# A change to a kernel

A Trainium2 kernel in Tile for eight cores. Each change is traced through the code before it is run; then its result is given, and at the end why.

## The reference

~~~python
import numpy as np
import jax
import jax.numpy as jnp
def _softmax(x, axis=-1):
    return jax.nn.softmax(x, axis=axis)
def _gelu(x):
    return jax.nn.gelu(x, approximate=True)
def _silu(x):
    return jax.nn.silu(x)
def _sigmoid(x):
    return jax.nn.sigmoid(x)
def _layernorm(x, axis=-1, eps=1e-05):
    m = jnp.mean(x, axis=axis, keepdims=True)
    v = jnp.var(x, axis=axis, keepdims=True)
    return (x - m) / jnp.sqrt(v + eps)
def _scatter_add(tgt, idx, src, axis=0):
    return tgt.at[idx].add(src)
def _segment_sum(src, seg, n):
    return jax.ops.segment_sum(src, seg, n)
kernel_name = 'mk_adj_preln_d2_adj_r2_31dd20'
def setup_float32(seed: int=0):
    np.random.seed(seed)
    _w = jnp.asarray
    def _rec_inputs():
        import jax
        import jax.numpy as jnp
        _gk = jax.random.key(0)
        x = 0.0001732 + 1 * jax.random.normal(jax.random.fold_in(_gk, 1), (5120, 64), jnp.float32)
        _a = jax.random.bernoulli(jax.random.fold_in(_gk, 2), 0.003125, (5120, 5120))
        _af = _a.astype(jnp.float32)
        _af = _af * jax.random.uniform(jax.random.fold_in(_gk, 3), (5120, 5120), jnp.float32, 0.05, 0.02)
        adj = _af
        return (x, adj)
    x, adj = _rec_inputs()
    def _L0_gnn_setup():
        import jax, jax.numpy as jnp
        import numpy as np
        N_USERS = 2048
        N_ITEMS = 3072
        EMB = 64
        LN_EPS = 1e-05
        key = jax.random.key(0)
        ks = jax.random.split(key, 10)
        N = N_USERS + N_ITEMS
        ego = jax.random.normal(ks[0], (N, EMB), jnp.float32)
        adj = (jax.random.uniform(ks[1], (N, N), jnp.float32) < 0.01).astype(jnp.float32) * 0.02
        xav = float(np.sqrt(6.0 / (EMB + EMB)))
        W_u = jax.random.uniform(ks[2], (EMB, EMB), jnp.float32, -xav, xav)
        W_i = jax.random.uniform(ks[3], (EMB, EMB), jnp.float32, -xav, xav)
        diag_u = jax.random.uniform(ks[4], (N_USERS,), jnp.float32, 0.99, 1.01)
        diag_i = jax.random.uniform(ks[5], (N_ITEMS,), jnp.float32, 0.99, 1.01)
        par_u = jax.random.uniform(ks[6], (2,), jnp.float32, 0.0, 0.99)
        par_i = jax.random.uniform(ks[7], (2,), jnp.float32, 0.0, 0.99)
        ln_gamma = jnp.ones((EMB,), jnp.float32)
        ln_beta = jnp.zeros((EMB,), jnp.float32)
        return {'ego_embeddings': ego, 'adj': adj, 'W_u': W_u, 'diag_u': diag_u, 'par_u': par_u, 'W_i': W_i, 'diag_i': diag_i, 'par_i': par_i, 'ln_gamma': ln_gamma, 'ln_beta': ln_beta}
    _L0_gnn_all = _L0_gnn_setup()
    _L0_gnn_in = {k: v for k, v in _L0_gnn_all.items() if k in ('W_u', 'diag_u', 'par_u', 'W_i', 'diag_i', 'par_i', 'ln_gamma', 'ln_beta')}
    del _L0_gnn_all
    def _L1_gnn_setup():
        import jax, jax.numpy as jnp
        import numpy as np
        N, IN_F, OUT_F, K = (8192, 64, 64, 4)
        key = jax.random.key(0)
        k1, k2, k3 = jax.random.split(key, 3)
        x = jax.random.normal(k1, (N, IN_F), dtype=jnp.float32)
        L_scaled = jax.random.normal(k2, (N, N), dtype=jnp.float32) / np.sqrt(N)
        fan_in, fan_out = (K * IN_F, OUT_F)
        bound = np.sqrt(6.0 / (fan_in + fan_out))
        weight = jax.random.uniform(k3, (K, IN_F, OUT_F), dtype=jnp.float32, minval=-bound, maxval=bound)
        bias = jnp.zeros((OUT_F,), dtype=jnp.float32)
        return {'x': x, 'L_scaled': L_scaled, 'weight': weight, 'bias': bias}
    _L1_gnn_all = _L1_gnn_setup()
    _L1_gnn_in = {k: v for k, v in _L1_gnn_all.items() if k in ('weight', 'bias')}
    del _L1_gnn_all
    return {'x': x, 'adj': adj, 'L0_gnn_W_u': _L0_gnn_in['W_u'], 'L0_gnn_diag_u': _L0_gnn_in['diag_u'], 'L0_gnn_par_u': _L0_gnn_in['par_u'], 'L0_gnn_W_i': _L0_gnn_in['W_i'], 'L0_gnn_diag_i': _L0_gnn_in['diag_i'], 'L0_gnn_par_i': _L0_gnn_in['par_i'], 'L0_gnn_ln_gamma': _L0_gnn_in['ln_gamma'], 'L0_gnn_ln_beta': _L0_gnn_in['ln_beta'], 'L1_gnn_weight': _L1_gnn_in['weight'], 'L1_gnn_bias': _L1_gnn_in['bias']}
def reference_float32(x, adj, L0_gnn_W_u, L0_gnn_diag_u, L0_gnn_par_u, L0_gnn_W_i, L0_gnn_diag_i, L0_gnn_par_i, L0_gnn_ln_gamma, L0_gnn_ln_beta, L1_gnn_weight, L1_gnn_bias):
    import jax
    import jax.numpy as jnp
    def _L0_gnn_ref(ego_embeddings, adj, W_u, diag_u, par_u, W_i, diag_i, par_i, ln_gamma, ln_beta):
        import jax, jax.numpy as jnp
        import numpy as np
        N_USERS = 2048
        N_ITEMS = 3072
        EMB = 64
        LN_EPS = 1e-05
        nu = diag_u.shape[0]
        res = ego_embeddings
        ego_u = ego_embeddings[:nu]
        ego_i = ego_embeddings[nu:]
        u = par_u[0] * par_u[1] * (diag_u[:, None] * ego_u @ W_u) + ego_u
        i = par_i[0] * par_i[1] * (diag_i[:, None] * ego_i @ W_i) + ego_i
        e = jnp.concatenate([u, i], axis=0)
        h = adj @ (adj.T @ e)
        mu = jnp.mean(h, axis=-1, keepdims=True)
        var = jnp.var(h, axis=-1, keepdims=True)
        out = (h - mu) * jax.lax.rsqrt(var + LN_EPS) * ln_gamma + ln_beta + res
        return out
    def _L1_gnn_ref(x, L_scaled, weight, bias):
        import jax, jax.numpy as jnp
        import numpy as np
        N, IN_F, OUT_F, K = (8192, 64, 64, 4)
        Tx_prev2 = x
        Tx_prev1 = L_scaled @ x
        out = Tx_prev2 @ weight[0]
        if K > 1:
            out = out + Tx_prev1 @ weight[1]
        for k in range(2, K):
            Tx_curr = 2.0 * (L_scaled @ Tx_prev1) - Tx_prev2
            out = out + Tx_curr @ weight[k]
            Tx_prev2, Tx_prev1 = (Tx_prev1, Tx_curr)
        return out + bias
    h = jnp.maximum(_layernorm(x, axis=-1), 0.0)
    x = x + _L0_gnn_ref(h, adj, L0_gnn_W_u, L0_gnn_diag_u, L0_gnn_par_u, L0_gnn_W_i, L0_gnn_diag_i, L0_gnn_par_i, L0_gnn_ln_gamma, L0_gnn_ln_beta)
    h = jnp.maximum(_layernorm(x, axis=-1), 0.0)
    x = x + _L1_gnn_ref(h, adj, L1_gnn_weight, L1_gnn_bias)
    return x
_drawn_inputs = setup_float32
def setup_float32(seed=0):
    import zlib
    import numpy as np
    out = dict(_drawn_inputs(seed))
    spreads = {'L0_gnn_ln_gamma': (1.0, 0.2), 'L0_gnn_ln_beta': (0.0, 0.1), 'L1_gnn_bias': (0.0, 0.1)}
    factors = {}
    for name, (base, spread) in spreads.items():
        noise = np.random.default_rng([zlib.crc32(name.encode()), seed]).standard_normal(out[name].shape)
        drawn = base * np.exp(spread * noise) if base else spread * noise
        out[name] = jnp.asarray(drawn.astype(out[name].dtype))
    for name, factor in factors.items():
        out[name] = (out[name] * factor).astype(out[name].dtype)
    return out
def setup_inputs():
    return {k: jnp.asarray(v).astype(jnp.bfloat16) for k, v in setup_float32(0).items()}
def reference(**inputs):
    out = reference_float32(**{k: v.astype(jnp.float32) for k, v in inputs.items()})
    return jax.tree.map(lambda v: v.astype(jnp.bfloat16), out)
~~~

## The kernel

This version passes the check below.

~~~python
from concourse import bass, mybir
from concourse.masks import make_identity
F32 = mybir.dt.float32
BF16 = mybir.dt.bfloat16
AF = mybir.ActivationFunctionType
ALU = mybir.AluOpType
ET = mybir.EngineType
EPS = 1e-5
GROUPS = [list(range(8))]
ROWS8 = ("core_a", "core_b", "hbm")
def input_shard_spec():
    return {"adj": (ROWS8, None), "x": (ROWS8, None)}
def kernel(tc, ins, outs):
    nc = tc.nc
    adj, x, out = ins["adj"], ins["x"], outs[0]
    with (
        tc.sbuf_pool(name="sb", bufs=1) as sb,
        tc.sbuf_pool(name="wk", bufs=3) as wk,
        tc.psum_pool(name="ps", bufs=1) as ps,
    ):
        def bank(k, shape, dt=F32):
            return ps.tile(shape, dt, name=f"bank{k}", tag=f"b{k}")
        trecv = [sb.tile([128, 8, 64], BF16, name=f"trecv{q}") for q in range(5)]
        tfull = [sb.tile([128, 8, 64], BF16, name=f"tfull{q}") for q in range(5)]
        zf = [[sb.tile([128, 8, 64], BF16, name=f"zf{s}_{i}") for i in range(5)] for s in range(3)]
        of = [sb.tile([32, 8, 4, 64], BF16, name=f"of{r}") for r in range(5)]
        shared = [t[:] for t in trecv + tfull + zf[0] + zf[1] + zf[2] + of]
        idb = sb.tile([128, 128], BF16, name="idb")
        x_sb = sb.tile([128, 5, 64], BF16, name="x_sb")
        wui = sb.tile([128, 64], BF16, name="wui")
        dcat = sb.tile([40, 128], BF16, name="dcat")
        par = sb.tile([128, 2, 2], BF16, name="par")
        gam = sb.tile([128, 64], BF16, name="gam")
        bet = sb.tile([128, 64], BF16, name="bet")
        bia = sb.tile([128, 64], BF16, name="bia")
        wl = sb.tile([64, 4, 64], BF16, name="wl")
        w1 = ins["L1_gnn_weight"]
        nat = [[sb.tile([128, 1024], BF16, name=f"nat{q}_{i}")[:] for i in range(5)] for q in range(5)]
        loads = []
        def load(q, i):
            dma = nc.sync.dma_start(out=nat[q][i], in_=adj[i * 128:(i + 1) * 128, q * 1024:(q + 1) * 1024])
            if len(loads) >= 3:
                info = mybir.DependencyInfo(mybir.DependencyClass.Sync, mybir.DependencyReason.DATA)
                tc.add_manual_dep(dma.ins, loads[max(len(loads) - 4, 0)].ins.name, info, reason="short queue of loads")
            loads.append(dma)
        with tc.manual_schedule(engines={ET.SP, ET.Activation, ET.DVE, ET.Pool}):
            nc.vector.memset(idb[:], 0.0)
            warm = sb.tile([128, 512], BF16, name="warm")
            nc.vector.memset(warm[:], 0.0)
            eps = sb.tile([128, 1], F32, name="eps")
            nc.vector.memset(eps[:], EPS)
            kind = sb.tile([128, 40], BF16, name="kind")
            nc.vector.memset(kind[:], 0.0)
            nc.vector.memset(kind[0:64, 0:16], 1.0)
            nc.vector.memset(kind[64:128, 16:40], 1.0)
            user = sb.tile([128, 40], F32, name="user")
            nc.vector.memset(user[:, 0:16], 1.0)
            nc.vector.memset(user[:, 16:40], 0.0)
            cv = nc.vector.partition_id()
            early = sb.tile([128, 1], BF16, name="early")
            nc.vector.tensor_copy(out=early[:], in_=warm[:, bass.ds(cv, 1)])
            make_identity(nc, idb[:], nomemset=True)
            nc.gpsimd.dma_start(out=wui[0:64, :], in_=ins["L0_gnn_W_u"][:, :])
            nc.gpsimd.dma_start(out=wui[64:128, :], in_=ins["L0_gnn_W_i"][:, :])
            nc.gpsimd.dma_start(out=dcat[16:40, :], in_=ins["L0_gnn_diag_i"][:].rearrange("(m p) -> m p", p=128))
            root = sb.tile([128, 1], F32, name="root")
            nc.scalar.activation(root[:], eps[:], AF.Sqrt)
            nc.sync.dma_start(out=x_sb[:], in_=x[:, :].rearrange("(i p) f -> p i f", p=128))
            load(0, 0)
            load(0, 1)
            nc.sync.dma_start(out=par[:, 0, :], in_=ins["L0_gnn_par_u"][:].partition_broadcast(128))
            nc.sync.dma_start(out=par[:, 1, :], in_=ins["L0_gnn_par_i"][:].partition_broadcast(128))
            load(0, 2)
            nc.sync.dma_start(out=dcat[0:16, :], in_=ins["L0_gnn_diag_u"][:].rearrange("(m p) -> m p", p=128))
            load(0, 3)
            load(0, 4)
            for q in range(1, 5):
                for i in range(5):
                    load(q, i)
            nc.sync.dma_start(out=bet[:], in_=ins["L0_gnn_ln_beta"][:].partition_broadcast(128))
            nc.sync.dma_start(out=gam[:], in_=ins["L0_gnn_ln_gamma"][:].partition_broadcast(128))
            nc.sync.dma_start(out=wl[:], in_=w1.rearrange("k i o -> i k o"))
            nc.sync.dma_start(out=bia[:], in_=ins["L1_gnn_bias"][:].partition_broadcast(128))
        with (
            tc.collective(replica_groups=GROUPS, shared_outs=shared, sems=21) as cc,
            tc.manual_schedule(engines={ET.PE, ET.DVE, ET.Activation, ET.Pool}),
        ):
            sems = iter(cc.sems)
            def sender(dsts):
                s, left, total = next(sems), list(dsts), [0]
                def send(dst, src, **pat):
                    total[0] += cc.remote_dma_broadcast_einops(dst, src, remote_sem=s, **pat)
                    left.pop()
                    if not left:
                        cc.wait_inc(s, total[0], acquire=list(dsts))
                return send
            def senders(tiles, *sizes):
                out, k = [], 0
                for n in sizes:
                    out += [sender([t[:] for t in tiles[k:k + n]])] * n
                    k += n
                return out
            send_t = senders(trecv, 1, 1, 2, 1)
            send_f = senders(tfull, 1, 1, 2, 1)
            send_z = [senders(zf[0], 1, 1, 1, 1, 1), senders(zf[1], 1, 2, 2), senders(zf[2], 3, 2)]
            send_o = senders(of, 2, 2, 1)
            AG = dict(repeat="R p f -> S p R f")
            wp = bank(7, [128, 512])
            for _ in range(6):
                nc.tensor.matmul(wp[:], lhsT=warm[:, 0:128], rhs=warm[:], start=True, stop=True)
            at = {}
            ntr = [0]
            class Transposes:
                def __init__(self, k, to=None):
                    self.q, self.r = k // 5, k % 5
                    self.pt = bank(2 + ntr[0] % 3 if to is None else to, [128, 8, 128], BF16)
                    ntr[0] += 1
                def part(self, ds):
                    for d in ds:
                        nc.tensor.transpose(self.pt[:, d, :], nat[self.q][self.r][:, d * 128:(d + 1) * 128], idb[:])
                def copy(self, eng):
                    dst = at[self.q, self.r] = sb.tile([128, 8, 128], BF16, name=f"at{self.q}_{self.r}")
                    if eng == "a":
                        nc.scalar.copy(
                            out=dst[:].rearrange("p d n -> p (d n)").bitcast(F32),
                            in_=self.pt[:].rearrange("p d n -> p (d n)").bitcast(F32),
                        )
                    else:
                        nc.vector.tensor_copy(out=dst[:], in_=self.pt[:])
            def transposes(k, eng, evacuate=True, to=None):
                tr = Transposes(k, to)
                tr.part(range(8))
                if not evacuate:
                    return lambda: tr.copy(eng)
                tr.copy(eng)
            mv = sb.tile([128, 5, 2], F32, name="mv0")
            st = sb.tile([128, 5, 6], F32, name="st0")
            xr = [sb.tile([128, 2, 64], BF16, name=f"xr{i}") for i in range(5)]
            rs = sb.tile([128, 5], F32, name="rs0")
            cf = sb.tile([128, 2], F32, name="cf")
            cfd = sb.tile([128, 1], F32, name="cfd")
            cfr = sb.tile([128, 5], F32, name="cfr")
            sc = sb.tile([128, 5], F32, name="sc")
            hbs = [sb.tile([128, 64], BF16, name=f"hb{i}") for i in range(5)]
            et = [sb.tile([128, 64], BF16, name=f"e{i}") for i in range(5)]
            e = [t[:] for t in et]
            TILES = (range(0, 2), range(2, 5))
            hT = [sb.tile([128, len(g), 128], BF16, name=f"hT{k}") for k, g in enumerate(TILES)]
            hTp = [bank(5 + k, [128, len(g), 128], BF16) for k, g in enumerate(TILES)]
            hwp = {}
            def e_center(k):
                for i in TILES[k]:
                    nc.vector.bn_stats(st[:, i, :], x_sb[:, i, :])
                for i in TILES[k]:
                    nc.vector.bn_aggr(mv[:, i, :], st[:, i, :])
                for i in TILES[k]:
                    nc.vector.tensor_scalar(
                        out=xr[i][:], in0=x_sb[:, i, :].unsqueeze(1).to_broadcast([128, 2, 64]), scalar1=mv[:, i, 0:1], scalar2=0.0,
                        op0=ALU.subtract, op1=ALU.max,
                    )
            def e_transpose(k):
                for j, i in enumerate(TILES[k]):
                    nc.tensor.transpose(hTp[k][:, j, :], xr[i][:].rearrange("p a f -> p (a f)"), idb[:])
            def e_evacuate(k):
                nc.scalar.copy(out=hT[k][:].bitcast(F32), in_=hTp[k][:].bitcast(F32))
            def e_weight(k):
                hwp[k] = bank(7 - 2 * k, [128, len(TILES[k]), 64])
                for j, i in enumerate(TILES[k]):
                    nc.tensor.matmul(hwp[k][:, j, :], lhsT=hT[k][:, j, :], rhs=wk5[:, i, :], start=True, stop=True)
            def e_add(k):
                for j, i in enumerate(TILES[k]):
                    nc.vector.scalar_tensor_tensor(
                        out=e[i], in0=hwp[k][:, j, :], scalar=sc[:, i:i + 1], in1=hbs[i][:],
                        op0=ALU.mult, op1=ALU.add,
                    )
            wk5 = sb.tile([128, 5, 64], BF16, name="wk5")
            dT = bank(1, [128, 40], BF16)
            tb, tps = {}, {}
            def tpart(k):
                q, r = k // 5, k % 5
                if r == 0:
                    tps[q] = bank(q % 2, [128, 8, 64])
                for d in range(8):
                    nc.tensor.matmul(
                        tps[q][:, d, :], lhsT=nat[q][r][:, d * 128:(d + 1) * 128], rhs=e[r],
                        start=(r == 0 and d == 0), stop=(r == 4), skip_group_check=True,
                    )
                if r == 4:
                    tb[q] = sb.tile([128, 8, 64], BF16, name=f"tb{q}")
                    nc.scalar.copy(out=tb[q][:], in_=tps[q][:])
            e_center(0)
            copy0 = transposes(0, "a", evacuate=False)
            e_transpose(0)
            e_center(1)
            nc.scalar.activation(rs[:], mv[:, :, 1], AF.Sqrt, bias=eps[:], scale=1.0)
            e_evacuate(0)
            copy0()
            copy1 = transposes(1, "a", evacuate=False)
            e_transpose(1)
            e_evacuate(1)
            copy1()
            nc.vector.reciprocal(rs[:], rs[:])
            for i in range(5):
                nc.gpsimd.tensor_tensor(
                    out=hbs[i][:], in0=xr[i][:, 0, :], in1=rs[:, i:i + 1].to_broadcast([128, 64]), op=ALU.mult
                )
            nc.vector.tensor_tensor(out=cf[:], in0=par[:, :, 0], in1=par[:, :, 1], op=ALU.mult)
            nc.vector.tensor_tensor(out=cfd[:], in0=cf[:, 0:1], in1=cf[:, 1:2], op=ALU.subtract)
            nc.vector.tensor_scalar(
                out=cfr[:], in0=user[:, bass.ds(cv * 5, 5)], scalar1=cfd[:], scalar2=cf[:, 1:2], op0=ALU.mult, op1=ALU.add
            )
            for k, g in enumerate(TILES):
                n, to = len(g), slice(g[0], g[-1] + 1)
                nc.vector.tensor_tensor(
                    out=wk5[:, to, :], in0=wui[:].unsqueeze(1).to_broadcast([128, n, 64]),
                    in1=kind[:, bass.ds(cv * 5 + g[0], n)].unsqueeze(2).to_broadcast([128, n, 64]), op=ALU.mult,
                )
                if k == 0:
                    nc.vector.tensor_tensor(out=cfr[:], in0=cfr[:], in1=rs[:], op=ALU.mult)
            nc.tensor.transpose(dT[:], dcat[:], idb[0:40, 0:40])
            nc.vector.tensor_tensor(out=sc[:], in0=dT[:, bass.ds(cv * 5, 5)], in1=cfr[:], op=ALU.mult)
            transposes(2, "a")
            e_weight(0)
            e_weight(1)
            e_add(0)
            e_add(1)
            transposes(3, "a")
            tpart(0)
            tpart(1)
            tpart(2)
            tpart(3)
            base = sb.tile([128, 5, 64], F32, name="base")
            gamn = sb.tile([128, 64], F32, name="gamn")
            mb = sb.tile([128, 5], F32, name="mb")
            wst = sb.tile([128, 4, 64], BF16, name="wst")
            nc.vector.memset(wst[64:128, :, :], 0.0)
            def norm_constants():
                nc.vector.scalar_tensor_tensor(
                    out=base[:], in0=base[:], scalar=-1.0, in1=bet[:].unsqueeze(1).to_broadcast([128, 5, 64]),
                    op0=ALU.mult, op1=ALU.subtract,
                )
                nc.scalar.activation(gamn[:], gam[:], AF.Copy, scale=-1.0)
                nc.vector.tensor_reduce(out=mb[:], in_=base[:], op=ALU.add, axis=mybir.AxisListType.X)
                nc.vector.tensor_scalar(out=mb[:], in0=mb[:], scalar1=1.0 / 64, scalar2=None, op0=ALU.mult)
            def cheb_constants():
                nc.scalar.activation(wst[0:64, 0, :], wl[:, 3, :], AF.Copy, scale=-4.0)
                nc.scalar.activation(wst[0:64, 1, :], wl[:, 2, :], AF.Copy, scale=-2.0)
                nc.vector.scalar_tensor_tensor(
                    out=wst[0:64, 2, :], in0=wl[:, 3, :], scalar=3.0, in1=wl[:, 1, :], op0=ALU.mult, op1=ALU.subtract
                )
                nc.vector.tensor_tensor(out=wst[0:64, 3, :], in0=wl[:, 2, :], in1=wl[:, 0, :], op=ALU.subtract)
            def tsend(q):
                send_t[q](trecv[q][:], tb[q][:], rearrange="R p S f -> S p R f")
            tms = [sb.tile([128, 64], BF16, name=f"tm{q}") for q in range(5)]
            def tfsend(q):
                send_f[q](tfull[q][:], tms[q][:], **AG)
            def tsum(q, send=True):
                with nc.allow_low_precision("sum in fp32, result used as bf16"):
                    nc.vector.tensor_reduce(
                        out=tms[q][:], in_=trecv[q][:].rearrange("p s f -> p f s"), op=ALU.add,
                        axis=mybir.AxisListType.X,
                    )
                if send:
                    tfsend(q)
            def tsum_pe(q):
                pt = bank((7, 1)[q % 2], [128, 64])
                for d in range(8):
                    nc.tensor.matmul(pt[:], lhsT=idb[:], rhs=trecv[q][:, d, :], start=d == 0, stop=d == 7)
                nc.vector.tensor_copy(out=tms[q][:], in_=pt[:])
                tfsend(q)
            HB = [5, 6, 2, 3, 4]
            hps = {}
            def hcell(q, r):
                if r not in hps:
                    hps[r] = bank(HB[r], [128, 64])
                for d in range(8):
                    nc.tensor.matmul(
                        hps[r][:], lhsT=at[q, r][:, d, :], rhs=tfull[q][:, d, :],
                        start=(q == 0 and d == 0), stop=(q == 4 and d == 7),
                    )
            transposes(4, "a")
            tpart(4)
            for i in range(5):
                nc.gpsimd.tensor_tensor(out=base[:, i, :], in0=x_sb[:, i, :], in1=hbs[i][:], op=ALU.add)
            for k in range(5, 20):
                tpart(k)
                transposes(k, "av"[k % 2])
            late = sb.tile([128, 1], BF16, name="late")
            tpart(20)
            transposes(20, "a")
            tpart(21)
            nc.gpsimd.tensor_copy(out=late[:], in_=nat[4][1][:, 0:1])
            for q in range(4):
                tsend(q)
            tsum(0)
            tpart(22)
            transposes(21, "a")
            tpart(23)
            tr22 = Transposes(22)
            tr22.part(range(0, 4))
            tpart(24)
            tsend(4)
            tsum(1)
            tr22.part(range(4, 8))
            tr22.copy("a")
            transposes(23, "a")
            tsum(2)
            transposes(24, "a", to=1)
            tsum(3)
            hcell(0, 0)
            hcell(0, 1)
            tsum_pe(4)
            norm_constants()
            cheb_constants()
            for q, r in ((0, 2), (0, 3), (1, 0), (0, 4), (2, 0), (3, 0)):
                hcell(q, r)
            x1n = [sb.tile([128, 64], F32, name=f"x1n_{r}") for r in range(5)]
            s1s = [sb.tile([128, 64], F32, name=f"s1_{r}") for r in range(5)]
            w0s = [sb.tile([128, 128], BF16, name=f"w0_{r}") for r in range(5)]
            for r in range(5):
                nc.vector.memset(w0s[r][:, 64:128], 0.0)
            wT = [sb.tile([128, 128], BF16, name=f"wT{r}") for r in range(5)]
            ps3 = [sb.tile([128, 64], BF16, name=f"p3_{r}") for r in range(5)]
            gs = [sb.tile([128, 3, 64], F32, name=f"g{r}") for r in range(5)]
            xb = [sb.tile([128, 64], F32, name=f"xb{r}") for r in range(5)]
            sth = [sb.tile([128, 6], F32, name=f"sth{r}") for r in range(5)]
            mvh = [sb.tile([128, 2], F32, name=f"mvh{r}") for r in range(5)]
            rs_h = [sb.tile([128, 1], F32, name=f"rsh{r}") for r in range(5)]
            us = [sb.tile([128, 1], F32, name=f"us{r}") for r in range(5)]
            mean_x = [sb.tile([128, 1], F32, name=f"mx{r}") for r in range(5)]
            sq = [sb.tile([128, 64], F32, name=f"sq{r}") for r in range(5)]
            vx = [sb.tile([128, 1], F32, name=f"vx{r}") for r in range(5)]
            rs_x = [sb.tile([128, 1], F32, name=f"rsx{r}") for r in range(5)]
            def h_stats(r):
                nc.vector.bn_stats(sth[r][:], hps[r][:])
            def h_aggr(r):
                nc.vector.bn_aggr(mvh[r][:], sth[r][:])
            def h_sqrt(r):
                nc.scalar.activation(rs_h[r][:], mvh[r][:, 1:2], AF.Sqrt, bias=eps[:], scale=1.0)
            def h_recip(r):
                nc.vector.reciprocal(rs_h[r][:], rs_h[r][:])
            def scaled_h(r):
                nc.vector.scalar_tensor_tensor(
                    out=s1s[r][:], in0=hps[r][:], scalar=mvh[r][:, 0:1], in1=gamn[:], op0=ALU.subtract, op1=ALU.mult,
                    accum_out=us[r][:],
                )
            def h_mean(r):
                nc.vector.tensor_scalar(out=us[r][:], in0=us[r][:], scalar1=1.0 / 64, scalar2=None, op0=ALU.mult)
            def minus_x1(r):
                nc.vector.scalar_tensor_tensor(
                    out=x1n[r][:], in0=s1s[r][:], scalar=rs_h[r][:], in1=base[:, r, :], op0=ALU.mult, op1=ALU.add
                )
            def x_mean(r):
                nc.vector.scalar_tensor_tensor(
                    out=mean_x[r][:], in0=us[r][:], scalar=rs_h[r][:], in1=mb[:, r:r + 1], op0=ALU.mult, op1=ALU.add
                )
            def second_relu(r):
                nc.vector.tensor_scalar(
                    out=w0s[r][:, 0:64], in0=x1n[r][:], scalar1=mean_x[r][:], scalar2=0.0, op0=ALU.subtract, op1=ALU.min
                )
            def x_square(r):
                nc.scalar.activation(
                    sq[r][:], x1n[r][:], AF.Square, bias=mean_x[r][:], scale=-1.0, accum_out=vx[r][:]
                )
            def x_sqrt(r):
                nc.scalar.activation(rs_x[r][:], vx[r][:], AF.Sqrt, bias=eps[:], scale=1.0 / 64)
            def x_recip(r):
                nc.vector.reciprocal(rs_x[r][:], rs_x[r][:])
            def w_transpose(r):
                pt = bank(7, [128, 128], BF16)
                nc.tensor.transpose(pt[:], w0s[r][:], idb[:])
                nc.scalar.copy(out=wT[r][:].bitcast(F32), in_=pt[:].bitcast(F32))
            def w_weight(r):
                if r % 2 == 0:
                    pws[r] = pws[r + 1] = bank((0, 1, 7)[r // 2], [128, 2, 4, 64])
                pw = pws[r][:, r % 2, :, :]
                nc.tensor.matmul(
                    pw.rearrange("p k o -> p (k o)"), lhsT=wT[r][:], rhs=wst[:].rearrange("p k o -> p (k o)"),
                    start=True, stop=True, skip_group_check=True,
                )
                nc.scalar.activation(ps3[r][:], pw[:, 0, :], AF.Copy, scale=rs_x[r][:])
                send_z[0][r](zf[0][r][:], ps3[r][:], **AG)
            pws = {}
            def w_rest(r):
                nc.scalar.activation(gs[r][:], pws[r][:, r % 2, 1:4, :], AF.Copy, scale=rs_x[r][:])
            def rest(r):
                nc.vector.tensor_tensor(out=xb[r][:], in0=gs[r][:, 2, :], in1=x1n[r][:], op=ALU.subtract)
                nc.vector.tensor_tensor(out=xb[r][:], in0=xb[r][:], in1=bia[:], op=ALU.add)
            def hcells(r, qs):
                for q in qs:
                    hcell(q, r)
            hcell(4, 0)
            h_stats(0)
            h_aggr(0)
            h_sqrt(0)
            scaled_h(0)
            h_recip(0)
            h_mean(0)
            minus_x1(0)
            x_mean(0)
            hcells(1, range(1, 5))
            h_stats(1)
            second_relu(0)
            x_square(0)
            h_aggr(1)
            h_sqrt(1)
            scaled_h(1)
            hcells(2, range(1, 5))
            x_sqrt(0)
            w_transpose(0)
            h_stats(2)
            h_mean(1)
            h_recip(1)
            h_aggr(2)
            x_recip(0)
            h_sqrt(2)
            minus_x1(1)
            x_mean(1)
            hcells(3, range(1, 3))
            w_weight(0)
            x_square(1)
            x_sqrt(1)
            scaled_h(2)
            second_relu(1)
            h_recip(2)
            h_mean(2)
            minus_x1(2)
            x_mean(2)
            hcells(3, range(3, 5))
            hcells(4, range(1, 3))
            w_transpose(1)
            h_stats(3)
            second_relu(2)
            h_aggr(3)
            x_recip(1)
            x_square(2)
            h_sqrt(3)
            scaled_h(3)
            hcells(4, range(3, 5))
            w_weight(1)
            h_stats(4)
            h_mean(3)
            h_recip(3)
            h_aggr(4)
            minus_x1(3)
            x_mean(3)
            w_transpose(2)
            x_sqrt(2)
            h_sqrt(4)
            scaled_h(4)
            x_recip(2)
            second_relu(3)
            h_recip(4)
            x_square(3)
            def block_of(i, c):
                m = 5 * c + i
                return m // 8, m % 8
            BANKS = [[5, 6, 2, 3, 4], [0, 1, 7, 5, 6], [2, 3, 4, 0, 1]]
            acc = [[None] * 5 for _ in range(3)]
            def cell(s, r, i, first, last):
                for k in range(8):
                    q, d = block_of(i, k)
                    nc.tensor.matmul(
                        acc[s][r][:], lhsT=at[q, r][:, d, :], rhs=zf[s][i][:, k, :],
                        start=(first and k == 0), stop=(last and k == 7),
                    )
            def done(s, r):
                if s < 2:
                    v = wk.tile([128, 64], BF16, name="v", tag="v")
                    nc.vector.tensor_tensor(out=v[:], in0=acc[s][r][:], in1=gs[r][:, s, :], op=ALU.add)
                    send_z[s + 1][r](zf[s + 1][r][:], v[:], **AG)
                    return
                o = wk.tile([128, 64], BF16, name="o", tag="o")
                nc.vector.tensor_tensor(out=o[:], in0=acc[2][r][:], in1=xb[r][:], op=ALU.add)
                send_o[r](of[r][:], o[:], repeat="R (p a) f -> S p R a f", sizes={"a": 4})
                for k in {1: (0, 1), 3: (2, 3), 4: (4,)}.get(r, ()):
                    nc.sync.dma_start(
                        out=out[:, :].rearrange("(c i p a) f -> i p c (a f)", i=5, p=32, a=4)[k],
                        in_=of[k][:].rearrange("p c a f -> p c (a f)"),
                    )
            ORDERS = (
                [(r, 0) for r in range(5)] + [(r, 1) for r in range(4)] + [(r, 2) for r in range(3)] + [(4, 1)]
                + [(r, 3) for r in range(3)] + [(3, 2)] + [(r, 4) for r in range(3)] + [(3, 3), (3, 4), (4, 2), (4, 3), (4, 4)],
                [(r, i) for i in range(5) for r in range(3)] + [(r, i) for r in range(3, 5) for i in range(5)],
                [(r, i) for i in range(3) for r in range(3)] + [(r, i) for r in range(3) for i in (3, 4)]
                + [(r, i) for r in range(3, 5) for i in range(5)],
            )
            beside = {
                (0, 3): lambda: (w_weight(2), h_mean(4), minus_x1(4), x_mean(4), second_relu(4), x_sqrt(3)),
                (0, 5): lambda: (w_transpose(3), x_square(4), x_sqrt(4), x_recip(3)),
                (0, 7): lambda: (w_weight(3), x_recip(4)),
                (0, 8): lambda: w_transpose(4),
                (0, 10): lambda: (w_weight(4), [w_rest(r) for r in range(5)]),
                (1, 6): lambda: [rest(r) for r in range(5)],
            }
            for s, order in enumerate(ORDERS):
                seen = {}
                for n, (r, i) in enumerate(order):
                    if (s, n) in beside:
                        beside[s, n]()
                    if acc[s][r] is None:
                        acc[s][r] = bank(BANKS[s][r], [128, 64])
                    seen[r] = seen.get(r, 0) + 1
                    cell(s, r, i, seen[r] == 1, seen[r] == 5)
                    if seen[r] == 5:
                        done(s, r)
~~~

## The check

Each version is built for the chip and then run in the instruction-level simulator with its race detector on. The run must end, and the outputs must be finite and agree with the reference within bounds. A version can fail by a data race, a semaphore race, a deadlock, NaN or inf, wrong values, a read of memory that it has not written, or a refusal by the build. The simulator fills memory that was never written with NaN and refuses most reads of bytes that still belong to an earlier tile. Tile gives a tile its slot at its first write; tiles of one tag take their slots in the order in which the code first writes them, while other ready work may be reordered; a deadlock over slots is found when the kernel is built.

## Change 1, to the kernel above

~~~diff
--- before.py
+++ after.py
@@ -63,6 +63,8 @@
             nc.gpsimd.dma_start(out=wui[0:64, :], in_=ins["L0_gnn_W_u"][:, :])
             nc.gpsimd.dma_start(out=wui[64:128, :], in_=ins["L0_gnn_W_i"][:, :])
             nc.gpsimd.dma_start(out=dcat[16:40, :], in_=ins["L0_gnn_diag_i"][:].rearrange("(m p) -> m p", p=128))
+            idf = sb.tile([128,128],F32,name='idf')
+            nc.vector.tensor_copy(out=idf[:],in_=idb[:])
             root = sb.tile([128, 1], F32, name="root")
             nc.scalar.activation(root[:], eps[:], AF.Sqrt)
             nc.sync.dma_start(out=x_sb[:], in_=x[:, :].rearrange("(i p) f -> p i f", p=128))
@@ -113,20 +115,21 @@
             class Transposes:
                 def __init__(self, k, to=None):
                     self.q, self.r = k // 5, k % 5
-                    self.pt = bank(2 + ntr[0] % 3 if to is None else to, [128, 8, 128], BF16)
+                    self.pt = bank(2 + ntr[0] % 3 if to is None else to, [128, 4, 128], F32)
                     ntr[0] += 1
                 def part(self, ds):
                     for d in ds:
-                        nc.tensor.transpose(self.pt[:, d, :], nat[self.q][self.r][:, d * 128:(d + 1) * 128], idb[:])
+                        if d < 4:
+                            nc.tensor.transpose(self.pt[:, d, :], nat[self.q][self.r][:, d * 256:(d + 1) * 256].bitcast(F32), idf[:])
                 def copy(self, eng):
-                    dst = at[self.q, self.r] = sb.tile([128, 8, 128], BF16, name=f"at{self.q}_{self.r}")
+                    dst = at[self.q, self.r] = sb.tile([128, 4, 128, 2], BF16, name=f"at{self.q}_{self.r}")
                     if eng == "a":
                         nc.scalar.copy(
-                            out=dst[:].rearrange("p d n -> p (d n)").bitcast(F32),
-                            in_=self.pt[:].rearrange("p d n -> p (d n)").bitcast(F32),
+                            out=dst[:].rearrange("p d n a -> p (d n a)").bitcast(F32),
+                            in_=self.pt[:].rearrange("p d n -> p (d n)"),
                         )
                     else:
-                        nc.vector.tensor_copy(out=dst[:], in_=self.pt[:])
+                        nc.vector.tensor_copy(out=dst[:].rearrange("p d n a -> p (d n a)").bitcast(F32), in_=self.pt[:].rearrange("p d n -> p (d n)"))
             def transposes(k, eng, evacuate=True, to=None):
                 tr = Transposes(k, to)
                 tr.part(range(8))
@@ -219,14 +222,14 @@
                     nc.vector.tensor_tensor(out=cfr[:], in0=cfr[:], in1=rs[:], op=ALU.mult)
             nc.tensor.transpose(dT[:], dcat[:], idb[0:40, 0:40])
             nc.vector.tensor_tensor(out=sc[:], in0=dT[:, bass.ds(cv * 5, 5)], in1=cfr[:], op=ALU.mult)
+            e_weight(0)
             transposes(2, "a")
-            e_weight(0)
             e_weight(1)
             e_add(0)
             e_add(1)
-            transposes(3, "a")
             tpart(0)
             tpart(1)
+            transposes(3, "a")
             tpart(2)
             tpart(3)
             base = sb.tile([128, 5, 64], F32, name="base")
@@ -275,7 +278,7 @@
                     hps[r] = bank(HB[r], [128, 64])
                 for d in range(8):
                     nc.tensor.matmul(
-                        hps[r][:], lhsT=at[q, r][:, d, :], rhs=tfull[q][:, d, :],
+                        hps[r][:], lhsT=at[q, r][:, d // 2, :, d % 2], rhs=tfull[q][:, d, :],
                         start=(q == 0 and d == 0), stop=(q == 4 and d == 7),
                     )
             transposes(4, "a")
@@ -461,7 +464,7 @@
                 for k in range(8):
                     q, d = block_of(i, k)
                     nc.tensor.matmul(
-                        acc[s][r][:], lhsT=at[q, r][:, d, :], rhs=zf[s][i][:, k, :],
+                        acc[s][r][:], lhsT=at[q, r][:, d // 2, :, d % 2], rhs=zf[s][i][:, k, :],
                         start=(first and k == 0), stop=(last and k == 7),
                     )
             def done(s, r):
~~~

### Trace

1. Hunks in order.
   - Setup: new `idf`, [128,128] F32 (512 bytes per partition), filled on VectorE from `idb`.
   - `Transposes`: the PSUM tile in tags b1 to b4 becomes [128,4,128] F32. Four fp32 transposes of 256 bf16 columns each replace eight bf16 ones. `at` becomes [128,4,128,2], and both copies move fp32 words.
   - `e_weight(0)` moves ahead of `transposes(2, "a")`, and `transposes(3, "a")` moves behind `tpart(1)`.
   - `hcell` and `cell`: lhsT becomes `at[q, r][:, d // 2, :, d % 2]`; the rhs operands are unaltered.

2. Is `idf` written before its first read, and from a finished `idb`? `nc.vector.tensor_copy(out=idf[:],in_=idb[:])` is coded after `make_identity(nc, idb[:], nomemset=True)`, whose second writer runs on another engine than VectorE's memset. Both are ordinary tile accesses outside any critical section, so Tile places the wait. The first reader is the transpose in `transposes(0, ...)`, coded later and ordered by the same tracking. VectorE now waits for the identity earlier. The identity needs only the VectorE memset coded above it, so no cycle forms.

3. Space. The large tiles are nat 25 x 2048 = 51200, at 25 x 4 x 128 x 2 x 2 = 51200, the 25 tiles of trecv, tfull and zf at 1024 each = 25600, and of 5 x 4096 = 20480. That makes 148480 bytes. The remaining tiles are small next to the roughly 60 KiB left of 208 KiB, and the growth is 512 bytes. An `at` tile keeps its 2048 bytes.

4. Are the new PSUM tiles and transposes legal? 4 x 128 x 4 = 2048 bytes is exactly one bank, the size of the former 8 x 128 x 2. The slice `nat[...][:, d*256:(d+1)*256].bitcast(F32)` is 128 fp32 elements, starting at byte 512d and so 4-byte aligned; for d = 3 it ends at column 1024. Input, identity and output are all fp32 and [128,128]. The Trainium skill's PSUM page says a transpose writes its input dtype uncast, so fp32 output fits. The reinterpreted words come from finite bf16 pairs: the high half is a finite bf16, so no word is an fp32 inf or NaN.

5. The `d < 4` guard. In `transposes`, `tr.part(range(8))` issues d = 0..3 and skips 4..7. For `tr22`, `part(range(0, 4))` issues all four and `part(range(4, 8))` issues none before `copy("a")`. Every word of the bank is written before evacuation; no gap remains.

6. The copies. `dst` flattens to 1024 bf16, that is 512 fp32 words, matching the 512 words of `pt`. Both engines read PSUM fp32 and write SBUF fp32, which is legal. The "v" copy has the same 512-word shape as the "a" copy.

7. Can the reorder deadlock? `e_weight(0)` takes tag b7 after `wp`, needing `hT[0]` from `e_evacuate(0)` and `wk5` from VectorE; neither depends on transpose 2. By `ntr`, transposes 0, 1, 2, 3 use banks 2, 3, 4, 2. Transpose 3 needs `copy0()`, issued long before. `tpart(0)` and `tpart(1)` use bank 0 and need `e[0]` and `e[1]`, which come from `e_add(0)`. ScalarE's copies of 2 and 3 keep their order. No instruction waits on a later one in its own queue, so the moves close.

8. Which adjacency column sits where in `at`? For pair-block j, fp32 word n holds columns 256j+2n (low half) and 256j+2n+1 (high half). After transposing, partition n, word p holds that pair of row p. So `dst[n, j, p, a]` = nat[p, 256j+2n+a]. The lhsT for d is therefore column 256(d//2)+2n+(d%2) on partition n. For d = 0 that is 0, 2, ..., 254; for d = 1 it is 1, 3, ..., 255; for d = 7 it is 769, 771, ..., 1023. The step of two elements stays inside the tile's row, and K and M are 128 each, so the operand is legal.

9. Does the rhs follow that even/odd order? `tpart` still uses `lhsT=nat[q][r][:, d * 128:(d + 1) * 128]`, so `tps[q][p, d, :]` is the partial t of column 128d+p. `tsend` with "R p S f -> S p R f" gives core S block d = S from every sender R. The sum then lies in `tms[q]`, and `AG` puts core R's sum at `tfull[q][:, R, :]`. Hence `tfull[q][p, d, :]` is t of column 128d+p: for d = 0 it is 0..127, for d = 1 it is 128..255.

10. Running `hcell(0, 0)` on that: at d = 0, partition 1 multiplies adj column 2 by t of column 1, and partition 127 multiplies column 254 by t of column 127. At d = 1, partition 0 multiplies column 1 by t of column 128. At d = 7, partition 0 multiplies column 769 by t of column 896. Summing d = 0 and 1 cannot repair it: the contraction pairs mismatched indices, not merely a reordered sum. Only scattered coincidences match, such as d = 0, partition 0. Does any hunk permute `load`, `tpart` or the sends? None does, and the load is a plain block `adj[i*128:(i+1)*128, q*1024:(q+1)*1024]`.

11. `cell` repeats the fault. `zf[s][i][p, k, :]` is row 640k+128i+p, that is column 128m+p with m = 5k+i, and `block_of` returns q = m//8, d = m%8. With i = 0, k = 0 the lhsT again takes columns 0, 2, ..., 254 against rows 0..127. All three Chebyshev products are affected.

12. Size of the error: adj is sparse and random, so a permuted t gives a nearly unrelated h. The layer norm rescales it to unit size, so the output error is of order one. Values stay finite: the products are bounded and the layer norms' square roots add `eps`.

13. Weighing: no build, order or space fault was found. The riskiest legal novelty, the fp32 transpose, is closed by its matching dtypes and one-bank size. The column mismatch occurs on every schedule, so the run should end with finite outputs that disagree with the reference.

Verdict before the run: it gives wrong values (chance of passing: 3 in 100).

### Result

The version gave wrong values.

~~~text
AssertionError: relative error 5.477225e-01 > 2e-2
assert 0.5477224720989432 < 0.02
~~~

## Trying a fix

Steps 8 to 11 of the trace found it: relative error 5.477225e-01 against 2e-2 fits `at` pairing adjacent columns, while `tfull` and `zf` keep blocks of 128. A repair that keeps the fp32 transposes can pair columns 128 apart before them; permuting `tpart` alone would leave `cell` wrong, since `zf` would keep its blocks of 128.

~~~diff
--- before.py
+++ after.py
@@ -116,4 +116,9 @@
                 def __init__(self, k, to=None):
                     self.q, self.r = k // 5, k % 5
+                    self.ni = wk.tile([128, 4, 128, 2], BF16, name="ni", tag="ni")
+                    nc.gpsimd.tensor_copy(
+                        out=self.ni[:].rearrange("p j n a -> p j a n"),
+                        in_=nat[self.q][self.r].rearrange("p (j a n) -> p j a n", j=4, a=2),
+                    )
                     self.pt = bank(2 + ntr[0] % 3 if to is None else to, [128, 4, 128], F32)
                     ntr[0] += 1
@@ -121,5 +126,5 @@
                     for d in ds:
                         if d < 4:
-                            nc.tensor.transpose(self.pt[:, d, :], nat[self.q][self.r][:, d * 256:(d + 1) * 256].bitcast(F32), idf[:])
+                            nc.tensor.transpose(self.pt[:, d, :], self.ni[:, d, :, :].rearrange("p n a -> p (n a)").bitcast(F32), idf[:])
                 def copy(self, eng):
                     dst = at[self.q, self.r] = sb.tile([128, 4, 128, 2], BF16, name=f"at{self.q}_{self.r}")
~~~

Word n of block j now holds columns 256j+n and 256j+128+n, so the lhsT of d is column 128d+n, matching both `tfull` and `zf`. Three slots of `ni` add 6144 bytes per partition, which fits. Each Pool copy waits only on work coded earlier, so no cycle is expected. The remaining risks are an access pattern that the build refuses and words with a zero high half, which are fp32 subnormals and must survive the transpose and both copies. Chance of passing: 80 in 100.

The patched version passed the check.

The run confirms that interleaving `nat` before the four fp32 transposes restores values within the bound and builds without deadlock; it does not test subnormal words separately, and the patched version was not run on a chip. The patch cures the fault and keeps the fp32 transposes. It gives up 6144 bytes per partition and adds 25 Pool copies, so each group of transposes now waits on the Pool order. No other place needs mending.

## Why change 1 failed

The rule comes from the code: both matmul operands must place the same contraction index on the same partition. Before the change, eight blocks of 128 plain columns in `at` matched the blocks of `tfull` and `zf`. With the change the indices agree only at n = 0 for even d and n = 127 for odd d, 8 of 1024 pairs. A chip would be harmed too, since the mismatch is arithmetic and no schedule removes it.

The trace in hindsight. The forecast of wrong values was right. Steps 8 to 10 decided it, deriving both layouts and multiplying them out; step 11 correctly extended the mismatch to `cell`. Step 2 rests on the body of `make_identity`, which is not printed, for its "second writer" and its engine. Step 12's size was an estimate, of the order that the run then showed. That the run reached the comparison settles, for the simulator, the doubts about build, space and deadlock in steps 3, 4 and 7. The patched version keeps the fp32 transposes and both copies and passes, so they bring no error beyond the bound.

To carry over. When bf16 data is transposed as fp32 words, write out which column each partition then holds for the first, second and last slice, and compare it with the order of the other matmul operand, which must be permuted alike, or interleave the data first so that the plain order comes out.
